# A change to a kernel

A Trainium2 kernel in raw Bass for eight cores. Each change is traced through the code before it is run; then its result is given, and at the end why.

## The inputs

From the reference program:

~~~python
kernel_name = 'mk_adaln_d1_jaxref_r8_8dbf39'
~~~

The reference program's inputs, by name, type and shape, before any split over the cores:

~~~text
L0_attn_x: float32 [8, 512, 128]
L0_attn_in_proj_w: float32 [256, 128]
L0_attn_in_proj_b: float32 [256]
L0_attn_conv_w: float32 [128, 1, 4]
L0_attn_conv_b: float32 [128]
L0_attn_A_log: float32 [128, 32]
L0_attn_B_w: float32 [32, 128]
L0_attn_B_b: float32 [32]
L0_attn_C_w: float32 [32, 128]
L0_attn_C_b: float32 [32]
L0_attn_dt_w: float32 [128, 128]
L0_attn_dt_b: float32 [128]
L0_attn_out_w: float32 [128, 128]
L0_attn_out_b: float32 [128]
L0_attn_ln_g: float32 [128]
L0_attn_ln_beta: float32 [128]
L0_ffn_Wg: float32 [128, 16]
L0_ffn_W1: float32 [16, 128, 256]
L0_ffn_b1: float32 [16, 256]
L0_ffn_W11: float32 [16, 128, 256]
L0_ffn_b11: float32 [16, 256]
L0_ffn_W2: float32 [16, 256, 128]
L0_ffn_b2: float32 [16, 128]
L0_ffn_Ws1: float32 [128, 512]
L0_ffn_bs1: float32 [512]
L0_ffn_Ws11: float32 [128, 512]
L0_ffn_bs11: float32 [512]
L0_ffn_Ws2: float32 [512, 128]
L0_ffn_bs2: float32 [128]
L0_c: float32 [8, 128]
L0_wmod: float32 [128, 768]
~~~

## The kernel

This version passes the check below. Parts that the changes do not touch are left out, as marked.

~~~python
from contextlib import ExitStack
import numpy as np
import concourse.bass as bass
from concourse import mybir
F32 = mybir.dt.float32
F32R = mybir.dt.float32r
ALU = mybir.AluOpType
ACT = mybir.ActivationFunctionType
AX = mybir.AxisListType
CORES = 8
T, D, N = 512, 128, 32
E, H, HS = 16, 256, 512
P = 128
TT = T // P
NB = 2
TB = T // NB
BT = TB // P
CHUNK = 64
KC = TB // CHUNK
DL = P // N
TILES = D // DL
G = 4
UNITS = TILES // G
SHARED = HS // H
NE = SHARED + E
MH = H // P
WE = 2 * H + MH * D + 2 * MH
XPAD, KW = 2, 4
EPS = 1e-5
EULER = 2.718281828459045
LIMIT = 10.0
HUGE = 3e38
CONST = dict(ct=P, cols=16, ident=P, win=2 * D, wdt=D, wb=P, wc=P, alog_d=N, restart=TB, wout=D, wg=E,
             lng=D, lnb=D, order=E, ysel=2 * N - DL, sel=N, alog_t=TILES)
IN_B, CONV_W, CONV_B, B_B, C_B, DT_B, OUT_B, BS2 = 0, 2, 6, 7, 8, 9, 10, 11
SIZES = [6, 7, 7, 6, 6]
FIRST = [sum(SIZES[:i]) for i in range(len(SIZES))]
NG = len(SIZES)
GM = max(SIZES)
STEPS = NB * NG
NU = STEPS * KC
HALF = NU // NB
SEG = 2 * CHUNK + 1
BRING = CRING = 3
IRING = 2
SRING = 4
GRING = 4
WE_B1, WE_B11 = WE - 2 * MH, WE - MH
EARLY_W = 0
AHEAD = 3
DEDICATED, LOWS = 4, [0, 0, 0, 1, 3]
NBIAS, LOW = NE * MH, 64
KB = LOW + NBIAS
class Chain:
    def __init__(self, eng, sem):
        self.eng, self.sem, self.n = eng, sem, 0
    def __call__(self, ins):
        ins.then_inc(self.sem, 1)
        self.n += 1
    def wait(self, but=0):
        self.eng.wait_ge(self.sem, self.n - but)
def schedule():
    def share(n, k):
        return range(-(-n * k // KC), -(-n * (k + 1) // KC))
    def sums(u):
        step, k = divmod(u, KC)
        if k < 2 and (step == 0 or step % NG == 0):
            return [("ysum", (step - 1, range(SIZES[-1]), 3, 4))] if step and k == 0 else []
        of = step - 1 if k < 2 else step
        n = SIZES[of % NG]
        out = [("ysum", (of, range(n // 2) if k % 2 == 0 else range(n // 2, n), 2 - k // 2 * 2, 4 - k // 2 * 2))]
        return out + [("ysum", (of, range(n), 2, 3))] * (k == 3 and step % NG == NG - 1)
    def unit(u, beside=(), experts=None, late=(), before_d=(), last=False):
        step, k = divmod(u, KC)
        x = experts
        out = []
        if u < HALF:
            out += [("d", u), ("seed", u)]
        else:
            if x is not None:
                out += [("hid", x)] + [("h11", x + 1)] * (x + 1 < NE)
            out += [("seed", u)]
        if u == 1:
            out += [("ub", 2), ("ub", 3)]
        elif u != 2 and u + 1 < NU:
            out += [("ub", u + 1)]
        if u > 1:
            out += [("prod", 0 if u == 2 else u - 1), ("wc", u)]
        out += sums(u)
        if x is not None and not last:
            out += [("second", x)]
        if u >= HALF:
            out += list(before_d) + [("d", u)]
        ahead = u + (2 if u < HALF - 1 else 1)
        if ahead < NU and u != HALF - 2:
            out += [("exp", ahead)]
        if u == 1:
            out += [("wc", 0), ("wc", 1)]
        out += list(beside)
        if x is not None:
            out += q(x + 2) * (x + 2 < NE) + h1(x + 4) * (x + 4 < NE)
        if k == 0:
            out += [("load_b", step + BRING - 1)] * (BRING <= step + BRING - 1 < STEPS)
        if k == KC - 1:
            out += [("load_c", step + CRING - 1)] * (CRING <= step + CRING - 1 < STEPS)
        if step + 1 < STEPS:
            n = SIZES[(step + 1) % NG]
            out += [("inv", (step + 1, j))
                    for j in (share(n, k) if step else range(AHEAD + (n - AHEAD) * max(k - 1, 0) // (KC - 1) * (k > 0),
                                                             AHEAD + (n - AHEAD) * k // (KC - 1)))]
        out += [("scan", u)]
        if u == 2:
            out += [("prod", 1)]
        if k == KC - 1 and u < HALF:
            out += [("save", u)]
        return out + list(late)
    def h1(x):
        return [("h1", x), ("act1", x)]
    def q(x):
        return [("q", x), ("gate", x)]
    def second_half(x):
        out = [("h11", x + 1)] * (NE + 1 < x + 1 < NB * NE) + [("hid", x)]
        if x + 2 < NB * NE:
            out += h1(x + 2)
        out += [("gate_t", 1)] * (x == NE + SHARED)
        out += [("second", x)] + [("acc_from", 1)] * (x == NE + SHARED) + [("acc", x - 1)] * (x > NE + SHARED)
        return out + [("lo", DEDICATED + LOWS[-1] + x - NE)] * (x - NE < NE - DEDICATED - LOWS[-1])
    items = [("exp", 0), ("ub", 0), ("steps", 1), ("exp", 1), ("ratios", 0)]
    w = EARLY_W
    for u in range(HALF):
# ... lines 131 to 152 left out
                split += 1
            items += unit(u, beside, x, last=u == NU - 1)
            x += 1
    items += [("prod", NU - 1)] + sums(NU) + [("gate_y", 1), ("res", 1)]
    rest = [[("hid", y)] + [("h11", y + 1)] * (y + 1 < NE) + [("second", y)] for y in range(x, NE)]
    mids = [[("mid0", 1), ("second", x - 1)], [("mid1", 1)], [("mid2", 1)], [("norm2", 1), ("mid3", 1)]]
    for j, m in enumerate(mids):
        items += m
        if rest:
            items += rest.pop(0)
            if not rest:
                items += [("warm", 6)]
        if j < 3:
            items += [("hi", e) for e in range(DEDICATED + 5 * j, min(DEDICATED + 5 * j + 5, NE))]
        items += [("lo", e) for e in range(DEDICATED + LOWS[j], DEDICATED + LOWS[j + 1])]
        if j == 3:
            items += [("low_h2", 1)]
    for r in rest:
        items += r
    items += [("h1", NE), ("logits", 1), ("h1", NE + 1), ("h11", NE), ("h11", NE + 1), ("mid4", 1), ("act1", NE), ("act1", NE + 1)]
    after = {NE: [("mid4b", 1)], NE + 1: [("mid5", 1), ("fin", 0)]}
    for y in range(NE, NB * NE):
        items += second_half(y) + after.get(y, [])
    items += [("acc", NB * NE - 1), ("fin", 1)]
    return items
def build(nc, x, consts, wmod, wexp, b2, out):
    items = schedule()
    with ExitStack() as ctx:
        def sb(name, cols, dt=F32, parts=P):
            return ctx.enter_context(nc.sbuf_tensor(name, [parts, cols], dt))
        def bank(name, n=1):
            return ctx.enter_context(nc.psum_tensor(name, [P, 512 * n], F32))
        def sem(name):
            return ctx.enter_context(nc.semaphore(name))
# ... lines 187 to 192 left out
        def cst(name):
            a, z = at[name]
            return cs[:, a:z]
        def col(i, rows=slice(0, P)):
            return cs[rows, at["cols"][0] + i:at["cols"][0] + i + 1]
        wmod_sb, b2_sb = sb("wmod_sb", 6 * D), sb("b2_sb", D, F32, E)
        Wall = sb("WE", NE * WE)
        W = [Wall[:, k * WE:(k + 1) * WE] for k in range(NE)]
# ... lines 201 to 206 left out
        SA, CA, SB, CB, SAB = (mc[:, i:i + 1] for i in range(5))
        gab, sgn, mag = sb("gab", 2 * D), sb("sgn", 2 * D), sb("mag", 2 * D)
        gg, gbias = sb("gg", D), sb("gbias", D)
        XG, X2 = sb("XG", T), X
        st, mv, ve, rstd, mexp = sb("st", 6 * TT), sb("mv", 2 * TT), sb("ve", TT), sb("rstd", TT), sb("mexp", TT)
        Xn, hT, hbT = sb("Xn", T), sb("hT", T), sb("hbT", T)
        XC = sb("XC", T + KW - 1)
        XS, ZG = sb("XS", T), sb("ZG", T)
# ... lines 215 to 217 left out
        BC = sb("BC", T, F32, 2 * N)
        absA, negA = sb("absA", N), sb("negA", N)
        R = [sb(f"R{b}", KC * N) for b in range(NB)]
        SC = sb("SC", N)
        DD = [sb(f"DD{i}", GM * SEG) for i in range(2)]
# ... lines 223 to 225 left out
        gt, pick = sb("gt", BT * E), sb("pick", BT * 2 * E)
# ... lines 227 to 230 left out
        gT = [sb(f"gT{b}", TB, F32, E) for b in range(NB)]
        GR = sb("GR", GRING * TB)
        acc = sb("acc", TB)
        S = [sb(f"S{i}", MH * TB) for i in range(SRING)]
        HID = [sb(f"HID{i}", MH * TB) for i in range(2)]
        fy = sb("fy", TB)
# ... lines 237 to 239 left out
        with ExitStack() as ring:
            def rows_of(name, count):
                return [ring.enter_context(nc.sbuf_tensor(f"{name}{i}", [P, GM * TB], F32)) for i in range(count)]
# ... lines 243 to 246 left out
        EB = [bank(f"e_{i}", 2) for i in range(2)]
        YSA = bank("y_sum")
        F0 = bank("f0")
        F12 = bank("f12", 2)
        F = [F0, F12[:, 0:512], F12[:, 512:1024]]
        HT_PS, XC_PS, Z_PS = F[0], [F[1], F[2]], YSA
        MOD_PS, MODR_PS, MODC_PS = EB[0][:, 0:512], F[0], F[0][:, 2 * D:2 * D + 2]
        DT_PS = [EB[1][:, 0:TB], YSA[:, 0:TB]]
        BC_PS = [EB[1][:, 512:512 + TB], YSA[:, TB:2 * TB]]
        B0_PS = F[1][:, 0:SIZES[0] * CHUNK]
        XC_PARTS = [slice(0, TB + 2 * KW), slice(TB + 2 * KW, T)]
        O_PS = [F[0], EB[0][:, 0:512]]
        H2_PS = [F[1], EB[1][:, 0:512]]
        LG_PS = [F[2], EB[0][:, 512:1024]]
        GT_PS = [F[1], EB[1][:, 0:512]]
        WARM_PS = F[2][:, 0:TB]
        YACC = [YSA[:, TB:2 * TB], EB[1][:, 512:512 + TB]]
        Y_PS = [EB[0][:, 0:TB], YSA[:, 0:TB]]
        def eb(u):
            return [EB[0], EB[1], F12][u % 3] if u < HALF else EB[u % 2]
        def eb_before(u):
            return u - (3 if u < HALF else 2)
        def h1_bank(x):
            return F[x % 2][:, :]
        def h11_bank(x):
            b, e = divmod(x, NE)
            return [F[2][:, :], EB[0][:, 512:1024]][e % 2 if b else 0]
        BCD = nc.dram_tensor("bc_rows", (NB * 2 * N, TB), F32).ap()
        GD = nc.dram_tensor("gate_rows", (E, TB), F32).ap()
        names = """g_first clipped c0_ready saved seed_ready shift_ready experts_set ld_x ld_ct ld_id ld_c1 ld_c2 ld_m1 ld_m2 dve_own act_own mexp_set d_set xc_set var_ready rstd_ready
            xn_ready xg_done sct_ready mod_ps modr_ps modc_ready hT_ps hT_ready inp_ps xc_ready z_ready
            conv_done xs_ready dt_ps bc_ps dtv_ready dte_ready dtl_ready bc_ready c_ready u_ready kap_ready r_ready
            abs_in abs_ready exp_done inv_done ub_done wc_done d_done prod_done ysum_done yg_done
            o_ps x2_ready xn2_ready h2T_ps h2T_ready lg_ps lg_read lgd_ready ex_ready gt_ready gT_ps gT_ready gd_stored
            h1_ps h11_ps a1_ready sg_ready acc_done b2_ps acc_set q_done hid_done second_done out_ready stored order_ready
            bcols_ready bsel_ready brows_ps bhi_ready brows_ready
            bias_in gab_in modb_ready pool_own b0_ps ub0_done h2H_ready h2L_ready hi_ready lo_ready lod_ready""".split()
        sems = {n: sem(n) for n in names}
# ... lines 285 to 289 left out
        def s(name):
            return sems[name]
        def blk(t, b):
            return t[:, b * TB:(b + 1) * TB]
        def tiles(ap, w=D):
            return ap.rearrange("p (j d) -> p j d", d=w)
        def where(u):
            step, k = divmod(u, KC)
            b, g = divmod(step, NG)
            return step, k, b, FIRST[g], SIZES[g]
        def inverses_before(step):
            return sum(SIZES[j % NG] for j in range(step))
        def segs(t, n):
            return t[:, 0:n * SEG].rearrange("p (n e) -> p n e", e=SEG)
        def chunk(t, n, k):
            return t[:, 0:n * TB].rearrange("p (n t) -> p n t", t=TB)[:, :, k * CHUNK:(k + 1) * CHUNK]
        def gate_tile(n):
            return GR[:, n % GRING * TB:(n % GRING + 1) * TB]
        def gate_row(eng, x):
            n = x - SHARED
            eng.wait_ge(s("sg_ready"), n - GRING + 1)
            eng.dma_start(gate_tile(n), GD[n:n + 1, :].broadcast_to([P, TB])
                         ).then_inc(g_loaded[n % GRING], 16)
        block = ctx.enter_context(nc.Block())
        @block.sync
        def _(sp):
            def consts_in(a, z, done):
                sp.dma_start(cs[:, a:z], consts[:, a:z]).then_inc(s(done), 16)
            sp.dma_start(X[:, :], x).then_inc(s("ld_x"), 16)
            consts_in(at["ident"][0], at["wdt"][0], "ld_id")
            sp.wait_ge(s("ld_x"), 16)
            consts_in(at["wdt"][0], at["wout"][0], "ld_c1")
            consts_in(at["wout"][0], loaded, "ld_c2")
            sp.dma_start(b2_sb[:, :], b2).then_inc(s("ld_c2"), 16)
            def rows(step, row0, tile):
                b, g = divmod(step, NG)
                n0, n = FIRST[g], SIZES[g]
                r0 = b * 2 * N + row0 + n0
                src = BCD[r0:r0 + n, :].rearrange("n t -> (n t)")
                return sp.dma_start(tile[:, 0:n * TB], src.unsqueeze(0).broadcast_to([P, n * TB]))
            def store_rows(b):
                sp.wait_ge(s("bc_ready"), b + 1)
                sp.dma_start(BCD[b * 2 * N:(b + 1) * 2 * N, :], blk(BC, b)).then_inc(bc_stored[b], 16)
                sp.wait_ge(bc_stored[b], 16)
            def load_w(k):
                sp.dma_start(W[k], wexp[k]).then_inc(w_loaded[k], 16)
            for k in range(EARLY_W):
                load_w(k)
            store_rows(0)
            for i in range(BRING):
                rows(i, 0, Bt[i]).then_inc(b_loaded[i], 16)
                rows(i, N, Ct[i]).then_inc(c_loaded[i], 16)
            for what, i in items:
                if what == "load_b":
                    sp.wait_ge(s("d_done"), KC * (i - BRING + 1))
                    rows(i, 0, Bt[i % BRING]).then_inc(b_loaded[i % BRING], 16)
                elif what == "load_c":
                    sp.wait_ge(s("ysum_done"), i - CRING + 1)
                    rows(i, N, Ct[i % CRING]).then_inc(c_loaded[i % CRING], 16)
                elif what == "store_rows":
                    store_rows(i)
                elif what == "load_w":
                    load_w(i)
                elif what == "load_bias":
                    sp.dma_start(bias_sb[:, :].rearrange("p (e b) -> p e b", e=NE),
                                 wexp[:, :, WE_B1:WE].rearrange("e p b -> p e b")).then_inc(s("bias_in"), 16)
                elif what == "gate" and SHARED <= i < NE - GRING:
                    gate_row(sp, i + GRING)
                elif what == "fin":
                    sp.wait_ge(s("out_ready"), i + 1)
                    sp.dma_start(blk(out, i), blk(X2, i)).then_inc(s("stored"), 16)
            sp.wait_ge(s("stored"), 16 * NB)
        @block.gpsimd
        def _(pool):
# ... lines 364 to 369 left out
            for t in DD:
                gp.memset(t[:, :], 0.0).then_inc(s("d_set"), 1)
            pool.wait_ge(s("d_set"), 2)
            for t in DD:
                gp.memset(segs(t, GM)[:, :, 0:1], HUGE).then_inc(s("d_set"), 1)
            pool.wait_ge(s("mexp_set"), 1)
            own(gp.memset(euler[:, :], EULER))
            def inv_std(n, w):
                pool.wait_ge(s("var_ready"), n + 1)
                gp.tensor_tensor(rstd[:, 0:w], ve[:, 0:w], mexp[:, 0:w], ALU.pow).then_inc(s("rstd_ready"), 1)
            inv_std(0, TT)
            pool.wait_ge(s("ld_id"), 16)
            gp.tensor_copy(y_order[:, :].rearrange("p (g u l) -> p g u l", g=G, l=DL),
                           cst("ident").rearrange("p (u g l) -> p g u l", g=G, l=DL)).then_inc(s("order_ready"), 1)
            pool.wait_ge(s("ld_c2"), 32)
            gp.tensor_scalar(experts[:, :], cst("order"), -1.0, float(E), ALU.mult, ALU.add).then_inc(s("experts_set"), 1)
            gp.tensor_tensor(bsel[:, :], cst("ident")[:, 0:NBIAS], cst("ident")[:, LOW:KB], ALU.add
                             ).then_inc(s("bsel_ready"), 1)
            for what, i in items:
# ... lines 389 to 428 left out
                elif what == "guards":
# ... lines 430 to 434 left out
                    own(gp.tensor_scalar(sgn[:, :], sgn[:, :], -1.0, None, ALU.add))
                    own.wait()
                    own(gp.tensor_tensor(gab[:, :], sgn[:, :], mag[:, :], ALU.mult))
                    own.wait()
                    own(gp.tensor_tensor(gg[:, :], gab[:, 0:D], cst("lng"), ALU.mult))
                    own(gp.tensor_tensor(gbias[:, :], gab[:, 0:D], cst("lnb"), ALU.mult))
                elif what == "bias":
                    pool.wait_ge(s("bias_in"), 16)
                    for layer in range(2):
                        for r0 in (0, LOW):
# ... lines 445 to 447 left out
                elif what == "mid4" and i:
                    pool.wait_ge(s("lgd_ready"), 2)
                    gp.tensor_tensor(ex[:, :], euler[:, :], below[:, :], ALU.pow).then_inc(s("ex_ready"), 1)
                elif what == "mid1":
                    inv_std(1 + 2 * i, BT)
                elif what == "mid2":
                    inv_std(2 + 2 * i, BT)
                    if i == 0:
                        own(gp.tensor_scalar(shift[:, :], mv[:, 0:2 * BT:2], -1.0, None, ALU.mult))
                        own.wait()
                        pool.wait_ge(s("rstd_ready"), 3)
                        gp.tensor_tensor(shift[:, :], shift[:, :], rstd[:, 0:BT], ALU.mult).then_inc(s("shift_ready"), 1)
                elif what == "lo" and i < DEDICATED:
                    pool.wait_ge(s("hi_ready"), i + 1)
                    gp.tensor_tensor(W1L[i][:, :], W[i][:, 0:2 * H], W1H[i][:, :].bitcast(F32), ALU.subtract
                                     ).then_inc(s("lo_ready"), 1)
                elif what == "gate" and i >= SHARED:
                    n = i - SHARED
                    t = tiles(S[i % SRING][:, :], TB)
                    pool.wait_ge(s("q_done"), i + 1)
                    if n < GRING:
                        pool.wait_ge(s("g_first"), 16)
                    else:
                        pool.wait_ge(g_loaded[n % GRING], 16 * (n // GRING))
                    gp.tensor_tensor(t, t, gate_tile(n).unsqueeze(1).broadcast_to([P, MH, TB]), ALU.mult
                                     ).then_inc(s("sg_ready"), 1)
        @block.tensor
        def _(pe):
# ... lines 476 to 483 left out
            for j in range(TT):
                pe.wait_ge(s("xn_ready"), j + 1)
                tr(HT_PS[:, j * P:(j + 1) * P], Xn[:, j * P:(j + 1) * P], ident).then_inc(s("hT_ps"), 1)
            for n, r in enumerate(XC_PARTS):
                pe.wait_ge(s("hT_ready"), n + 1)
# ... lines 489 to 491 left out
            def steps(b):
                pe.wait_ge(s("xs_ready"), b + 1)
                if b:
                    pe.wait_ge(s("z_ready"), 1)
                cols = blk(XS, b)
                mm(BC_PS[b][0:N, :], cst("wb")[:, 0:N], cols, start=True, stop=True)
                mm(BC_PS[b][N:2 * N, :], cst("wc")[:, 0:N], cols, start=True, stop=True).then_inc(s("bc_ps"), 1)
                mm(DT_PS[b], cst("wdt"), cols, start=True, stop=True).then_inc(s("dt_ps"), 1)
# ... lines 500 to 515 left out
            last.then_inc(s("modr_ps"), 1)
            pe.wait_ge(s("order_ready"), 1)
            def y_sum(step, states, cols, first):
                for j in states:
                    last = mm(YSA[:, cols], y_order[:, :],
                              Ct[step % CRING][:, j * TB + cols.start:j * TB + cols.stop],
                              start=first and j == 0, stop=False, skip_group_check=True)
                return last
            def first_layer(dst, x, c0):
                b, e = divmod(x, NE)
                to = [dst[:, m * TB:(m + 1) * TB] for m in range(MH)]
                if b == 0:
                    pe.wait_ge(w_loaded[e], 16)
                part = [slice(c0 + m * P, c0 + (m + 1) * P) for m in range(MH)]
                if b:
                    if e < DEDICATED:
                        pe.wait_ge(s("lo_ready"), e + 1)
                    else:
                        pe.wait_ge(s("lod_ready"), e - DEDICATED + 1)
                    for m in range(MH):
                        mm(to[m], W1H[e][:, part[m]], h2H[:, :], start=m == 0, stop=False, skip_group_check=True)
                        mm(to[m], W1L[e][:, part[m]], h2H[:, :], start=False, stop=False, skip_group_check=True)
                    if x == NE:
                        pe.wait_ge(s("h2L_ready"), 1)
                    for m in range(MH):
                        last = mm(to[m], W1H[e][:, part[m]], h2L[:, :], start=False, stop=m == MH - 1, skip_group_check=True)
                    return last
                for m in range(MH):
                    mm(to[m], brows[1 if c0 else 0][0:KB, :], bsel[0:KB, e * MH + m:e * MH + m + 1].broadcast_to([KB, TB]),
                       start=m == 0, stop=False, skip_group_check=True)
                for m in range(MH):
                    last = mm(to[m], W[e][:, part[m]], h2T[b][:, :], start=False, stop=m == MH - 1, skip_group_check=True)
                return last
            def second(x):
                b, e = divmod(x, NE)
                if e == 0:
                    for j in range(BT):
                        mm(YACC[b][:, j * D:(j + 1) * D], col(BS2).broadcast_to([P, P]), ident, start=b > 0 and j == 0,
                           stop=False, skip_group_check=True)
                if e == SHARED:
                    pe.wait_ge(s("gT_ready"), b + 1)
                    for j in range(BT):
                        last = mm(YACC[b][:, j * D:(j + 1) * D], gT[b][:, j * P:(j + 1) * P], b2_sb[:, :], start=False,
                                  stop=b > 0 and j == BT - 1, skip_group_check=True)
                    last.then_inc(s("b2_ps"), 1)
                alone = b > 0 and e >= SHARED
                to = Y_PS[e % 2] if alone else YACC[b]
                if alone and e < SHARED + 2:
                    pe.wait_ge(s("out_ready"), 1)
                elif alone:
                    pe.wait_ge(s("acc_done"), BT * (e - SHARED - 1))
                pe.wait_ge(s("hid_done"), x + 1)
                for m in range(MH):
                    for j in range(BT):
                        last = mm(to[:, j * D:(j + 1) * D], HID[x % 2][:, m * TB + j * P:m * TB + (j + 1) * P],
                                  W[e][:, 2 * H + m * D:2 * H + (m + 1) * D], start=alone and m == 0 and j == 0,
                                  stop=(alone or e == NE - 1) and m == MH - 1, skip_group_check=True)
                last.then_inc(s("second_done"), 1)
            for what, i in items:
                if what == "ysum":
# ... lines 576 to 586 left out
                elif what == "res":
                    if i == 0:
                        pe.wait_ge(s("brows_ready"), 2)
                    else:
                        pe.wait_ge(s("prod_done"), NU - 1)
                    for j in range(BT):
                        cols = slice(j * P, (j + 1) * P)
# ... lines 594 to 602 left out
                elif what == "mid3":
# ... lines 604 to 606 left out
                        last = tr(H2_PS[i][:, cols], X2n[:, cols], ident)
                    last.then_inc(s("h2T_ps"), 1)
                    if i:
                        for _ in range(4):
                            mm(WARM_PS, ident, blk(hbT, 1), start=True, stop=True)
                        pe.wait_ge(s("h2H_ready"), 1)
                elif what == "logits":
                    pe.wait_ge(s("h2T_ready"), i + 1)
# ... lines 615 to 629 left out
                elif what == "h1":
# ... lines 631 to 635 left out
                    if i == 1:
                        pe.wait_ge(s("gT_ready"), 1)
                    elif 2 <= i < NE + 2:
                        pe.wait_ge(s("q_done"), min(i - 1, NE))
                    elif i >= 2:
                        pe.wait_ge(s("a1_ready"), i - 1)
                    first_layer(h1_bank(i), i, 0).then_inc(s("h1_ps"), 1)
                elif what == "h11":
                    if i == 0:
                        pe.wait_ge(s("lg_read"), BT)
                    elif i <= NE:
                        pe.wait_ge(s("hid_done"), i)
                    else:
                        if i == NE + 1:
                            pe.wait_ge(s("lg_read"), BT * NB)
                        pe.wait_ge(s("hid_done"), i - 1)
                    first_layer(h11_bank(i), i, H).then_inc(s("h11_ps"), 1)
                elif what == "second":
                    second(i)
                elif what == "warm":
                    for _ in range(i):
                        mm(WARM_PS, ident, blk(hbT, 1), start=True, stop=True)
        @block.scalar
        def _(act):
            A = nc.scalar.activation
# ... lines 661 to 673 left out
            for n, r in enumerate(XC_PARTS):
                act.wait_ge(s("inp_ps"), n + 1)
                A(XC[:, XPAD + r.start:XPAD + r.stop], XC_PS[n][:, r], ACT.Identity, bias=col(IN_B)).then_inc(s("xc_ready"), 1)
            A(hbT[:, :], HT_PS[:, :], ACT.Identity, scale=CA, bias=SAB).then_inc(s("hT_ready"), 1)
            def xs(b):
                act.wait_ge(s("conv_done"), b + 1)
                A(blk(XS, b), blk(XS, b), ACT.Silu).then_inc(s("xs_ready"), 1)
            def soft(b):
                act.wait_ge(s("dtv_ready"), b + 1)
                A(blk(DT, b), blk(DT, b), ACT.Exp).then_inc(s("dte_ready"), 1)
                act.wait_ge(s("dte_ready"), b + 1)
                A(blk(DT, b), blk(DT, b), ACT.Ln, bias=1.0).then_inc(s("dtl_ready"), 1)
            def ratios(b):
                act.wait_ge(s("kap_ready"), b + 1)
                for k in range(0 if b else 1, KC):
                    last = A(R[b][:, k * N:(k + 1) * N], (negA if b else absA)[:, :], ACT.Exp,
                             scale=kap[:, b * KC + k:b * KC + k + 1])
                last.then_inc(s("r_ready"), 1)
# ... lines 692 to 702 left out
            for what, i in items:
# ... lines 704 to 744 left out
                elif what == "hi":
                    if i == DEDICATED:
                        act.wait_ge(s("prod_done"), NU)
                        act.wait_ge(s("ysum_done"), STEPS)
                    nc.scalar.copy(W1H[i][:, :], W[i][:, 0:2 * H]).then_inc(s("hi_ready"), 1)
                elif what == "norm2" and i == 0:
                    act.wait_ge(s("shift_ready"), 1)
# ... lines 752 to 764 left out
                elif what == "gate_t":
                    act.wait_ge(s("gT_ps"), i + 1)
                    nc.scalar.copy(gT[i][:, :], GT_PS[i][0:E, TB:2 * TB]).then_inc(s("gT_ready"), 1)
                    if i == 0:
                        act.wait_ge(s("gT_ready"), 1)
                        act.dma_start(GD[:, :], gT[0][:, :]).then_inc(s("gd_stored"), 16)
                elif what == "acc_from":
                    act.wait_ge(s("b2_ps"), 2)
                    nc.scalar.copy(acc[:, :], YACC[i]).then_inc(s("acc_set"), 1)
                elif what == "brows":
                    act.wait_ge(s("brows_ps"), 1)
                    for layer in range(2):
                        last = nc.scalar.copy(brows[layer][0:KB, :], F[0][0:KB, layer * P:(layer + 1) * P])
                    last.then_inc(s("bhi_ready"), 1)
                elif what == "act1":
                    b, e = divmod(i, NE)
                    if i >= SRING:
                        act.wait_ge(s("hid_done"), i - SRING + 1)
                    act.wait_ge(s("h1_ps"), i + 1)
                    if b == 0:
                        A(S[i % SRING][:, :], h1_bank(i), ACT.Tanh, scale=0.5).then_inc(s("a1_ready"), 1)
                    else:
                        for m in range(MH):
                            last = A(S[i % SRING][:, m * TB:(m + 1) * TB], h1_bank(i)[:, m * TB:(m + 1) * TB], ACT.Silu,
                                     bias=W[e][:, WE_B1 + m:WE_B1 + m + 1])
                        last.then_inc(s("a1_ready"), 1)
        @block.vector
        def _(dve):
            V = nc.vector
            own = Chain(dve, s("dve_own"))
            def stats(src, n, w):
                for j in range(w):
                    own(V.bn_stats(st[:, 6 * j:6 * j + 6], src[:, j * P:(j + 1) * P]))
                own.wait()
                for j in range(w):
                    own(V.bn_aggr(mv[:, 2 * j:2 * j + 2], st[:, 6 * j:6 * j + 6]))
                own.wait()
                V.tensor_scalar(ve[:, 0:w], mv[:, 1:2 * w:2], EPS, None, ALU.add).then_inc(s("var_ready"), 1)
# ... lines 803 to 819 left out
            def conv(b):
                y = blk(XS, b)
                def tap(k):
                    return XC[:, b * TB + k:b * TB + k + TB]
                own(V.tensor_scalar(y, tap(0), col(CONV_W), col(CONV_B), ALU.mult, ALU.add))
                for k in range(1, KW):
                    own.wait()
                    ins = V.scalar_tensor_tensor(out=y, in0=tap(k), scalar=col(CONV_W + k), in1=y,
                                                 op0=ALU.mult, op1=ALU.add)
                    if k < KW - 1:
                        own(ins)
                ins.then_inc(s("conv_done"), 1)
            def steps(b):
                dve.wait_ge(s("bc_ps"), b + 1)
                if b:
                    dve.wait_ge(s("dt_ps"), b + 1)
                V.tensor_scalar(blk(BC, b), BC_PS[b][0:2 * N, :], bcb[0:2 * N, :], None, ALU.add
                                ).then_inc(s("bc_ready"), 1)
                dve.wait_ge(s("dt_ps"), b + 1)
                V.tensor_scalar(blk(DT, b), DT_PS[b], col(DT_B), 0.0, ALU.add, ALU.min
                                ).then_inc(s("dtv_ready"), 1)
            def sums(b):
                dt, c, c0, m = blk(DT, b), blk(CC, b), blk(C0, b), CHUNK // 2 - 1
                dve.wait_ge(s("dtl_ready"), b + 1)
                own(V.tensor_scalar(dt, dt, 0.001, 0.2, ALU.max, ALU.min))
                own.wait()
                own(V.tensor_tensor_scan(c0, cst("restart"), dt, 0.0, ALU.mult, ALU.add))
                own.wait()
                c, c0 = (v.rearrange("p (k t) -> p k t", k=KC) for v in (c, c0))
                V.tensor_tensor(c, c0, c0[:, :, m:m + 1].broadcast_to([P, KC, CHUNK]), ALU.subtract
                                ).then_inc(s("c_ready"), 1)
                V.scalar_tensor_tensor(out=blk(U, b), in0=dt, scalar=-1.0 / LIMIT, in1=blk(XS, b),
                                       op0=ALU.mult, op1=ALU.mult).then_inc(s("u_ready"), 1)
                dve.wait_ge(s("c_ready"), b + 1)
                ka = kap[:, b * KC:(b + 1) * KC]
                V.scalar_tensor_tensor(out=ka[:, 1:KC], in0=c[:, 0:KC - 1, CHUNK - 1], scalar=-1.0,
                                       in1=c0[:, 1:KC, m], op0=ALU.mult, op1=ALU.subtract).then_inc(s("kap_ready"), 1)
# ... lines 857 to 862 left out
            def pairs(ap):
                return ap.rearrange("p (j k) -> p j k", j=BT)[:, :, 0:2].unsqueeze(3).broadcast_to([P, BT, 2, E])
            for what, i in items:
# ... lines 866 to 885 left out
                elif what == "d":
# ... lines 887 to 889 left out
                    if i:
                        dve.wait_ge(s("ub_done"), i)
                    V.tensor_tensor(d, e, chunk(Bt[step % BRING], n, k) if i else d, ALU.mult).then_inc(s("d_done"), 1)
                elif what == "scan":
                    step, k, b, n0, n = where(i)
                    own.wait()
                    dve.wait_ge(s("d_done"), i + 1)
                    e = eb(i)[:, 0:n * SEG]
                    own(V.tensor_tensor_scan(e, DD[i % 2][:, 0:n * SEG], e, 0.0, ALU.subtract, ALU.min))
                elif what == "save":
                    step, k, b, n0, n = where(i)
                    own.wait()
                    V.tensor_copy(SC[:, n0:n0 + n], segs(eb(i), n)[:, :, SEG - 1]).then_inc(s("saved"), 1)
                elif what == "prod":
                    step, k, b, n0, n = where(i)
                    dve.wait_ge(s("wc_done"), i + 1)
                    own.wait()
                    r = chunk(Ct[step % CRING], n, k)
                    V.tensor_tensor(r, segs(eb(i), n)[:, :, 2:SEG:2], r, ALU.mult).then_inc(s("prod_done"), 1)
                elif what == "steps":
                    steps(i)
                elif what == "sums":
                    dve.wait_ge(s("clipped"), 1)
                    V.tensor_tensor_scan(blk(C0, i), cst("restart"), blk(DT, i), 0.0, ALU.mult, ALU.add).then_inc(s("c0_ready"), 1)
                elif what == "lo" and i >= DEDICATED:
                    dve.wait_ge(s("hi_ready"), i + 1)
                    V.tensor_tensor(W1L[i][:, :], W[i][:, 0:2 * H], W1H[i][:, :].bitcast(F32), ALU.subtract
                                    ).then_inc(s("lod_ready"), 1)
# ... lines 918 to 933 left out
                elif what == "mid2":
                    own.wait()
                    dve.wait_ge(s("rstd_ready"), 2 + 2 * i)
                    for j in range(BT):
# ... lines 938 to 980 left out
                elif what == "hid":
# ... lines 982 to 987 left out
                    elif e >= SHARED:
                        dve.wait_ge(s("sg_ready"), e - SHARED + 1)
                    else:
                        dve.wait_ge(s("q_done"), i + 1)
                    if b == 0:
                        V.scalar_tensor_tensor(out=HID[i % 2][:, :], in0=h11_bank(i), scalar=0.5, in1=S[i % SRING][:, :],
                                               op0=ALU.mult, op1=ALU.mult).then_inc(s("hid_done"), 1)
                    else:
                        for m in range(MH):
                            r = slice(m * TB, (m + 1) * TB)
                            last = V.scalar_tensor_tensor(out=HID[i % 2][:, r], in0=h11_bank(i)[:, r],
                                                          scalar=W[e][:, WE_B11 + m:WE_B11 + m + 1], in1=S[i % SRING][:, r],
                                                          op0=ALU.add, op1=ALU.mult)
                        last.then_inc(s("hid_done"), 1)
                elif what == "bias_low":
                    dve.wait_ge(s("bhi_ready"), 1)
# ... lines 1004 to 1006 left out
                elif what == "acc":
                    e = i - NE
                    dve.wait_ge(s("second_done"), i + 1)
                    if e == SHARED:
                        dve.wait_ge(s("gt_ready"), 2)
                        dve.wait_ge(s("acc_set"), 1)
                    else:
                        dve.wait_ge(s("acc_done"), BT * (e - SHARED))
                    for j in range(BT):
                        r = slice(j * D, (j + 1) * D)
                        V.scalar_tensor_tensor(out=acc[:, r], in0=Y_PS[e % 2][:, r],
                                               scalar=gt[:, j * E + e - SHARED:j * E + e - SHARED + 1],
                                               in1=acc[:, r], op0=ALU.mult, op1=ALU.add
                                               ).then_inc(s("acc_done"), 1)
                elif what == "fin":
                    dve.wait_ge(s("second_done"), NE * (i + 1))
                    if i:
                        dve.wait_ge(s("acc_done"), BT * E)
                    y = acc[:, :] if i else YACC[0]
                    own(V.tensor_tensor(tiles(fy[:, :]), tiles(y), gab[:, D:2 * D].unsqueeze(1).broadcast_to([P, BT, D]),
                                        ALU.mult))
                    own.wait()
                    V.tensor_tensor(blk(X2, i), fy[:, :], blk(X2, i), ALU.add).then_inc(s("out_ready"), 1)
def kernel(**inputs):
    import concourse.bacc as bacc
    from concourse.bass_utils import run_bass_kernel_spmd
    arrays, shared = lay_out(inputs)
    nc = bacc.Bacc("TRN2", target_bir_lowering=False, num_devices=CORES)
    program(nc, {**arrays[0], **shared})
    r = run_bass_kernel_spmd(nc, [{**a, **shared} for a in arrays], core_ids=list(range(CORES)))
    ys = [r.results[c]["out_0"].reshape(P, TT, D).transpose(1, 0, 2).reshape(T, D) for c in range(CORES)]
    return np.stack(ys)
def program(nc, arrays):
    aps = {k: nc.dram_tensor(k, v.shape, mybir.dt.from_np(v.dtype), kind="ExternalInput").ap()
           for k, v in arrays.items()}
    out = nc.dram_tensor("out_0", (P, T), F32, kind="ExternalOutput").ap()
    build(nc, aps["in_x"], aps["in_consts"], aps["in_wmod"], aps["in_wexp"], aps["in_b2"], out)
def lay_out(inputs):
    g = {k: np.asarray(v) for k, v in inputs.items()}
    def a(name):
        return g["L0_attn_" + name]
    def f(name):
        return g["L0_ffn_" + name]
    def row(v):
        return np.broadcast_to(v[None, :], (P, v.shape[0]))
    def hidden_cols(v):
        return v.reshape(MH, P).T
# ... lines 1054 to 1057 left out
    cols[:, B_B] = np.tile(a("B_b"), DL)
    cols[:, C_B] = np.tile(a("C_b"), DL)
# ... lines 1060 to 1077 left out
    for c in range(CORES):
        parts = dict(
            win=np.concatenate([win[:, 0:D], win[:, D:][:, y_rows]], axis=1), wdt=a("dt_w").T, wb=np.tile(a("B_w").T, (1, DL)), wc=np.tile(a("C_w").T, (1, DL)),
            wout=a("out_w").T[y_rows], wg=f("Wg"), ident=np.eye(P, dtype=np.float32), ct=np.tile(g["L0_c"][c][:, None], (1, P)),
            alog_d=a("A_log"), alog_t=alog_t, cols=cols, lng=row(a("ln_g")), lnb=row(a("ln_beta")), ysel=ysel,
            order=row(np.arange(E, 0, -1).astype(np.float32)), restart=row(restart),
            sel=np.tile(np.eye(N, dtype=np.float32), (P // N, 1)))
# ... lines 1085 to 1089 left out
~~~

## The check

Each version is built for the chip and then run in the instruction-level simulator with its race detector on. The run must end, and the outputs must be finite and agree with the reference within bounds. A version can fail by a data race, a semaphore race, a deadlock, NaN or inf, wrong values, a read of memory that it has not written, or a refusal by the build. The simulator fills memory that was never written with NaN and refuses most reads of bytes that still belong to an earlier tile.

## Change 1, to the kernel above

~~~diff
--- before.py
+++ after.py
@@ -48,7 +48,7 @@
 WE_B1, WE_B11 = WE - 2 * MH, WE - MH
 EARLY_W = 0
 AHEAD = 3
-DEDICATED, LOWS = 4, [0, 0, 0, 1, 3]
+DEDICATED, LOWS, LOW_FROM = 4, 2, 2
 NBIAS, LOW = NE * MH, 64
 KB = LOW + NBIAS
 class Chain:
@@ -122,9 +122,11 @@
         out = [("h11", x + 1)] * (NE + 1 < x + 1 < NB * NE) + [("hid", x)]
         if x + 2 < NB * NE:
             out += h1(x + 2)
-        out += [("gate_t", 1)] * (x == NE + SHARED)
-        out += [("second", x)] + [("acc_from", 1)] * (x == NE + SHARED) + [("acc", x - 1)] * (x > NE + SHARED)
-        return out + [("lo", DEDICATED + LOWS[-1] + x - NE)] * (x - NE < NE - DEDICATED - LOWS[-1])
+        e = x - NE
+        out += [("gate_t", 1)] * (e == 4) + [("b2", 1)] * (e == 5)
+        out += [("second", x)] + [("acc", x - 1)] * (e > SHARED) + [("acc_shared", 1)] * (e == 7)
+        low = DEDICATED + LOWS + e - LOW_FROM
+        return out + [("lo", low)] * (DEDICATED + LOWS <= low < NE)
     items = [("exp", 0), ("ub", 0), ("steps", 1), ("exp", 1), ("ratios", 0)]
     w = EARLY_W
     for u in range(HALF):
@@ -153,27 +155,15 @@
                 split += 1
             items += unit(u, beside, x, last=u == NU - 1)
             x += 1
-    items += [("prod", NU - 1)] + sums(NU) + [("gate_y", 1), ("res", 1)]
+    items += [("prod", NU - 1), ("res", 1)] + sums(NU) + [("gate_y", 1)]
     rest = [[("hid", y)] + [("h11", y + 1)] * (y + 1 < NE) + [("second", y)] for y in range(x, NE)]
-    mids = [[("mid0", 1), ("second", x - 1)], [("mid1", 1)], [("mid2", 1)], [("norm2", 1), ("mid3", 1)]]
-    for j, m in enumerate(mids):
-        items += m
-        if rest:
-            items += rest.pop(0)
-            if not rest:
-                items += [("warm", 6)]
-        if j < 3:
-            items += [("hi", e) for e in range(DEDICATED + 5 * j, min(DEDICATED + 5 * j + 5, NE))]
-        items += [("lo", e) for e in range(DEDICATED + LOWS[j], DEDICATED + LOWS[j + 1])]
-        if j == 3:
-            items += [("low_h2", 1)]
-    for r in rest:
-        items += r
+    groups = [("hi", e) for e in range(DEDICATED, NE)]
+    items += [("mid0", 1), ("second", x - 1)] + rest[0] + groups[:5] + [("mid1", 1)] + groups[5:10] + [("mid2", 1), ("warm", 2)]
+    items += rest[1] + groups[10:] + [("norm2", 1)] + [("lo", DEDICATED + j) for j in range(LOWS)] + [("mid3", 1), ("low_h2", 1)]
     items += [("h1", NE), ("logits", 1), ("h1", NE + 1), ("h11", NE), ("h11", NE + 1), ("mid4", 1), ("act1", NE), ("act1", NE + 1)]
-    after = {NE: [("mid4b", 1)], NE + 1: [("mid5", 1), ("fin", 0)]}
+    after = {NE + 1: [("mid5", 1)], NE + 2: [("fin", 0)], NB * NE - 1: [("rest", 1), ("last", 1)]}
     for y in range(NE, NB * NE):
         items += second_half(y) + after.get(y, [])
-    items += [("acc", NB * NE - 1), ("fin", 1)]
     return items
 def build(nc, x, consts, wmod, wexp, b2, out):
     items = schedule()
@@ -278,7 +268,7 @@
             conv_done xs_ready dt_ps bc_ps dtv_ready dte_ready dtl_ready bc_ready c_ready u_ready kap_ready r_ready
             abs_in abs_ready exp_done inv_done ub_done wc_done d_done prod_done ysum_done yg_done
             o_ps x2_ready xn2_ready h2T_ps h2T_ready lg_ps lg_read lgd_ready ex_ready gt_ready gT_ps gT_ready gd_stored
-            h1_ps h11_ps a1_ready sg_ready acc_done b2_ps acc_set q_done hid_done second_done out_ready stored order_ready
+            h1_ps h11_ps a1_ready sg_ready acc_done b2_ps shared_done q_done hid_done second_done out_ready stored order_ready
             bcols_ready bsel_ready brows_ps bhi_ready brows_ready
             bias_in gab_in modb_ready pool_own b0_ps ub0_done h2H_ready h2L_ready hi_ready lo_ready lod_ready""".split()
         sems = {n: sem(n) for n in names}
@@ -355,7 +345,7 @@
                                  wexp[:, :, WE_B1:WE].rearrange("e p b -> p e b")).then_inc(s("bias_in"), 16)
                 elif what == "gate" and SHARED <= i < NE - GRING:
                     gate_row(sp, i + GRING)
-                elif what == "fin":
+                elif what in ("fin", "last"):
                     sp.wait_ge(s("out_ready"), i + 1)
                     sp.dma_start(blk(out, i), blk(X2, i)).then_inc(s("stored"), 16)
             sp.wait_ge(s("stored"), 16 * NB)
@@ -457,8 +447,10 @@
                         own.wait()
                         pool.wait_ge(s("rstd_ready"), 3)
                         gp.tensor_tensor(shift[:, :], shift[:, :], rstd[:, 0:BT], ALU.mult).then_inc(s("shift_ready"), 1)
-                elif what == "lo" and i < DEDICATED:
+                elif what == "lo" and not DEDICATED <= i < DEDICATED + LOWS:
                     pool.wait_ge(s("hi_ready"), i + 1)
+                    if i >= DEDICATED:
+                        pool.wait_ge(s("hid_done"), NE + i + 1 - DEDICATED - LOWS + LOW_FROM)
                     gp.tensor_tensor(W1L[i][:, :], W[i][:, 0:2 * H], W1H[i][:, :].bitcast(F32), ALU.subtract
                                      ).then_inc(s("lo_ready"), 1)
                 elif what == "gate" and i >= SHARED:
@@ -530,6 +522,8 @@
                 if b:
                     if e < DEDICATED:
                         pe.wait_ge(s("lo_ready"), e + 1)
+                    elif e >= DEDICATED + LOWS:
+                        pe.wait_ge(s("lo_ready"), e + 1 - LOWS)
                     else:
                         pe.wait_ge(s("lod_ready"), e - DEDICATED + 1)
                     for m in range(MH):
@@ -546,18 +540,20 @@
                 for m in range(MH):
                     last = mm(to[m], W[e][:, part[m]], h2T[b][:, :], start=False, stop=m == MH - 1, skip_group_check=True)
                 return last
+            def shared_bias(b):
+                pe.wait_ge(s("gT_ready"), b + 1)
+                for j in range(BT):
+                    last = mm(YACC[b][:, j * D:(j + 1) * D], gT[b][:, j * P:(j + 1) * P], b2_sb[:, :], start=False,
+                              stop=b > 0 and j == BT - 1, skip_group_check=True)
+                last.then_inc(s("b2_ps"), 1)
             def second(x):
                 b, e = divmod(x, NE)
                 if e == 0:
                     for j in range(BT):
                         mm(YACC[b][:, j * D:(j + 1) * D], col(BS2).broadcast_to([P, P]), ident, start=b > 0 and j == 0,
                            stop=False, skip_group_check=True)
-                if e == SHARED:
-                    pe.wait_ge(s("gT_ready"), b + 1)
-                    for j in range(BT):
-                        last = mm(YACC[b][:, j * D:(j + 1) * D], gT[b][:, j * P:(j + 1) * P], b2_sb[:, :], start=False,
-                                  stop=b > 0 and j == BT - 1, skip_group_check=True)
-                    last.then_inc(s("b2_ps"), 1)
+                if e == SHARED and b == 0:
+                    shared_bias(0)
                 alone = b > 0 and e >= SHARED
                 to = Y_PS[e % 2] if alone else YACC[b]
                 if alone and e < SHARED + 2:
@@ -607,7 +603,7 @@
                         last = tr(H2_PS[i][:, cols], X2n[:, cols], ident)
                     last.then_inc(s("h2T_ps"), 1)
                     if i:
-                        for _ in range(4):
+                        for _ in range(2):
                             mm(WARM_PS, ident, blk(hbT, 1), start=True, stop=True)
                         pe.wait_ge(s("h2H_ready"), 1)
                 elif what == "logits":
@@ -652,6 +648,8 @@
                     first_layer(h11_bank(i), i, H).then_inc(s("h11_ps"), 1)
                 elif what == "second":
                     second(i)
+                elif what == "b2":
+                    shared_bias(i)
                 elif what == "warm":
                     for _ in range(i):
                         mm(WARM_PS, ident, blk(hbT, 1), start=True, stop=True)
@@ -768,9 +766,6 @@
                     if i == 0:
                         act.wait_ge(s("gT_ready"), 1)
                         act.dma_start(GD[:, :], gT[0][:, :]).then_inc(s("gd_stored"), 16)
-                elif what == "acc_from":
-                    act.wait_ge(s("b2_ps"), 2)
-                    nc.scalar.copy(acc[:, :], YACC[i]).then_inc(s("acc_set"), 1)
                 elif what == "brows":
                     act.wait_ge(s("brows_ps"), 1)
                     for layer in range(2):
@@ -911,7 +906,7 @@
                 elif what == "sums":
                     dve.wait_ge(s("clipped"), 1)
                     V.tensor_tensor_scan(blk(C0, i), cst("restart"), blk(DT, i), 0.0, ALU.mult, ALU.add).then_inc(s("c0_ready"), 1)
-                elif what == "lo" and i >= DEDICATED:
+                elif what == "lo" and DEDICATED <= i < DEDICATED + LOWS:
                     dve.wait_ge(s("hi_ready"), i + 1)
                     V.tensor_tensor(W1L[i][:, :], W[i][:, 0:2 * H], W1H[i][:, :].bitcast(F32), ALU.subtract
                                     ).then_inc(s("lod_ready"), 1)
@@ -1009,21 +1004,39 @@
                     dve.wait_ge(s("second_done"), i + 1)
                     if e == SHARED:
                         dve.wait_ge(s("gt_ready"), 2)
-                        dve.wait_ge(s("acc_set"), 1)
                     else:
                         dve.wait_ge(s("acc_done"), BT * (e - SHARED))
                     for j in range(BT):
                         r = slice(j * D, (j + 1) * D)
-                        V.scalar_tensor_tensor(out=acc[:, r], in0=Y_PS[e % 2][:, r],
-                                               scalar=gt[:, j * E + e - SHARED:j * E + e - SHARED + 1],
-                                               in1=acc[:, r], op0=ALU.mult, op1=ALU.add
-                                               ).then_inc(s("acc_done"), 1)
+                        gate = gt[:, j * E + e - SHARED:j * E + e - SHARED + 1]
+                        if e == SHARED:
+                            V.tensor_scalar(acc[:, r], Y_PS[e % 2][:, r], gate, None, ALU.mult).then_inc(s("acc_done"), 1)
+                        else:
+                            V.scalar_tensor_tensor(out=acc[:, r], in0=Y_PS[e % 2][:, r], scalar=gate, in1=acc[:, r],
+                                                   op0=ALU.mult, op1=ALU.add).then_inc(s("acc_done"), 1)
+                elif what == "acc_shared":
+                    dve.wait_ge(s("b2_ps"), 2)
+                    dve.wait_ge(s("acc_done"), BT * (7 - SHARED))
+                    own(V.tensor_tensor(acc[:, :], YACC[1], acc[:, :], ALU.add))
+                    own.wait()
+                elif what == "rest":
+                    dve.wait_ge(s("acc_done"), BT * (E - 1))
+                    own(V.tensor_tensor(tiles(fy[:, :]), tiles(acc[:, :]), gab[:, D:2 * D].unsqueeze(1).broadcast_to([P, BT, D]),
+                                        ALU.mult))
+                    own.wait()
+                    own(V.tensor_tensor(blk(X2, i), fy[:, :], blk(X2, i), ALU.add))
+                    own.wait()
+                elif what == "last":
+                    dve.wait_ge(s("second_done"), NB * NE)
+                    for j in range(BT):
+                        r = slice(j * D, (j + 1) * D)
+                        own(V.scalar_tensor_tensor(out=fy[:, r], in0=Y_PS[(NE - 1) % 2][:, r], scalar=gt[:, j * E + E - 1:j * E + E],
+                                                   in1=gab[:, D:2 * D], op0=ALU.mult, op1=ALU.mult))
+                    own.wait()
+                    V.tensor_tensor(blk(X2, i), fy[:, :], blk(X2, i), ALU.add).then_inc(s("out_ready"), 1)
                 elif what == "fin":
                     dve.wait_ge(s("second_done"), NE * (i + 1))
-                    if i:
-                        dve.wait_ge(s("acc_done"), BT * E)
-                    y = acc[:, :] if i else YACC[0]
-                    own(V.tensor_tensor(tiles(fy[:, :]), tiles(y), gab[:, D:2 * D].unsqueeze(1).broadcast_to([P, BT, D]),
+                    own(V.tensor_tensor(tiles(fy[:, :]), tiles(YACC[i]), gab[:, D:2 * D].unsqueeze(1).broadcast_to([P, BT, D]),
                                         ALU.mult))
                     own.wait()
                     V.tensor_tensor(blk(X2, i), fy[:, :], blk(X2, i), ALU.add).then_inc(s("out_ready"), 1)
~~~

### Trace

1. The hunks, in order.
- Constants: `LOWS` becomes the scalar 2, and `LOW_FROM = 2` is new.
- `second_half`: `gate_t` moves to e=4, `b2` comes at e=5, `acc_shared` at e=7, and the `lo` placement changes. Semaphores touched include gT_ready, b2_ps, lo_ready.
- Tail of `schedule`: `res` goes before the last sums, `warm` becomes 2 and moves, rest[1] moves after `mid2`, `mid4b` leaves `after`, `fin` 0 moves to NE+2, and `rest`/`last` are new.
- Names: acc_set is replaced by shared_done.
- sync: `last` also stores X2.
- Pool: `lo` for i≥6, with a hid_done wait.
- PE: the lo_ready wait for e≥6, `shared_bias`, 2 warm matmuls in `mid3`, items `b2` and `warm`.
- ACT: `acc_from` is removed.
- DVE: `lo` for 4 and 5 only; `acc`, `acc_shared`, `rest`, `last`, `fin`.

2. Constants. SHARED = 512//256 = 2, NE = 18, TB = 256, KC = 4, STEPS = 10, NU = 40, HALF = 20. For `lo`, low = 4+2+e−2 = e+4, kept for 6..17, so e = 2..13. The range `hi` 4..17 holds 14 items, split 5+5+4. All indices are covered.

3. Do lo_ready counts still match? Pool increments for 0..3, then for 6..17, so i=6 gives 5 and i=17 gives 16. PE waits `e + 1 - LOWS`: 5 for e=6, 11 for e=12, 16 for e=17. DVE gives lod_ready 1 and 2 for 4 and 5, and PE waits 1 and 2. These agree.

4. Can the new Pool wait close a cycle? For i=6 it is hid_done ≥ 18+6+1−4−2+2 = 21, which is hid of x=20 (e=2). The consumer h1(24) is issued in second_half(22), after h11(21) and second(20). For i=17 the wait is 32, hid(31), while h1(35) is issued in second_half(33). hid(k) needs only h11(k), already issued. No cycle arises. W1L operands keep the form of the Pool path for i<4, and hi_ready orders them behind the `prod_done`/`ysum_done` waits of `hi` 4.

5. `res` 1 moved before the last sums. It waits `prod_done` ≥ 39. prod runs 0,1,2,…, so 39 covers unit 38, in EB[0]. O_PS[1] is EB[0][:,0:512]; unit 39 sits in EB[1]. The wait therefore still covers the destination bank. The matmul lines are left out; the printed wait does not name yg_done.

6. How long is `rest`? A unit with expert x emits q(x+2); the remaining experts need q(16) and q(17) emitted, and rest items contain no q. So the last unit's x is at least 15 and rest has at most two entries. The new code indexes rest[0] and rest[1], so a build that gets through has x = 16: rest[0] = hid 16, h11 17, second 16; rest[1] = hid 17, second 17 (no h11, since 18 < 18 is false). The line that sets the first x is left out.

7. Does moving `warm` keep its bank free? Old order: rest[0], hi, mid1, rest[1], then `("warm", 6)`. PE reached warm only after second(17), whose `pe.wait_ge(s("hid_done"), x + 1)` is hid_done ≥ 18. New order: `... rest[0] + groups[:5] + [("mid1", 1)] + groups[5:10] + [("mid2", 1), ("warm", 2)]`, then `rest[1]`.
The bank: `WARM_PS = F[2][:, 0:TB]`, with F[2] = F12[:,512:1024], columns 0..255. The other user at this place: `h11_bank` returns `[F[2][:, :], EB[0][:, 512:1024]][e % 2 if b else 0]`; for x=17, b=0, so F[2]. first_layer for h11(17) writes columns 0..511 of F[2], m=0 in 0..255.
So PE issues h11(17) into F[2], second(16), then two warm matmuls with `start=True` into F[2][:,0:256]. DVE reads `in0=h11_bank(i)` in hid(17), which lies after mid1 and mid2 in its own stream.

8. Is there any wait that puts hid(17) before warm? The `warm` handler has only the `mm(WARM_PS, ident, blk(hbT, 1), ...)` loop. The waits before it on PE are h11(17): hid_done ≥ 17, and second(16): hid_done ≥ 17; both mean hid(16). For any left-out PE handler of mid1 or mid2, a wait on hid(17) itself would demand an explicit count that the printed code first gives in second(17), later. Nothing orders the DVE read after the PE write.
In the other direction, hid(17) waits for an h11_ps count (lines left out), which says nothing about warm. The pair of PE write and DVE read on one bank is unordered. The Trainium skill's PSUM page says that a TensorE write and a VectorE read of one bank and quadrant at the same time is an error, and that a first matmul overwrites. With PE ahead, half of expert 17's second projection would be replaced by a row copy of hbT, so values are wrong as well; the unordered access itself holds on every schedule.

9. The 2 warm matmuls in `mid3` write F[2] also, but after second(17) with hid_done ≥ 18. That place closes.

10. acc path. At e=3, `acc` 20 (e=2) uses tensor_scalar to initialise acc, so no unwritten read. `acc_shared` at e=7 comes after acc(24), e=6: acc_done = 2·5 = 10, matching `BT * (7 - SHARED)`. b2_ps 2 is given by `b2` at e=5, before it on PE. `own.wait()` orders the next acc. `rest` waits 2·15 = 30: acc of e=2..16. `last` waits second_done 36 and reads Y_PS[1], the bank of e=17; gt column j·16+15 is right. fy is guarded by own.wait.

11. `fin` 0 after second_half(20): second(20) waits out_ready 1; DVE reaches fin 0 after hid(20), which needs only h11(20). No cycle. gate_t at e=4 precedes the b2 wait on gT_ready 2.

12. `("mid4b", 1)` is no longer emitted. Its handler, if it exists, is left out, so whether gt_ready 2 still comes cannot be settled here; if it mattered, it would show later in the run than step 7.

13. Ranking: the warm matmuls against hid(17)'s read of F[2] come first in time and are unordered on every schedule; wrong values would be the consequence, and a missing mid4b a later, uncertain one. The forecast is a report of a data race on bank F[2].

Verdict before the run: it fails with a data race (chance of passing: 5 in 100).

### Result

The version failed with a data race.

~~~text
PsumBankConflict: PSUM bank conflict (core 0): DVE READ(f12) and the earlier PE WRITE(f12) both use PSUM bank 7, partitions 0-31, and nothing orders them: the earlier instruction is PE instruction #412 and engine DVE is only synchronized with PE instructions through #406.
Prior Instruction I-1139 :  PE Matmult out=[dt.float32@f12_set+512:[[1024, 128], [1, 256]]] in=[dt.float32@hbT_set+256:[[512, 128], [1, 256]], dt.float32@cs_set+144:[[1616, 128], [1, 128]]] start_tensor_calc=True stop_tensor_calc=True tile_size=(128, 128) tile_position=(0, 0) 
Current Instruction I-3025 : DVE TensorScalarPtr wait:S[sg_ready]>=16 out=[dt.float32@HID1_set:[[512, 128], [1, 512]]] in=[dt.float32@f12_set+512:[[1024, 128], [1, 512]], 0.5, dt.float32@S1_set:[[512, 128], [1, 512]]] op0=AluOpType.mult reverse0=False op1=AluOpType.mult reverse1=False apply_transpose=False is_tensor_scalar_addr=False is_scalar_tensor_tensor=True is_tensor_tensor_scan=False negate_second_output=False  update:S[hid_done]++1
~~~

## Trying a fix

Steps 7 and 8 found it: PE #412, a warm matmul, writes columns 0 to 255 of `F[2]` (f12+512, bank 7), and DVE's hid(17) reads that bank, synchronized only through PE #406. The warm item must follow second(17), whose `hid_done` wait reaches 18.

~~~diff
--- before.py
+++ after.py
@@ -159,6 +159,6 @@
     rest = [[("hid", y)] + [("h11", y + 1)] * (y + 1 < NE) + [("second", y)] for y in range(x, NE)]
     groups = [("hi", e) for e in range(DEDICATED, NE)]
-    items += [("mid0", 1), ("second", x - 1)] + rest[0] + groups[:5] + [("mid1", 1)] + groups[5:10] + [("mid2", 1), ("warm", 2)]
-    items += rest[1] + groups[10:] + [("norm2", 1)] + [("lo", DEDICATED + j) for j in range(LOWS)] + [("mid3", 1), ("low_h2", 1)]
+    items += [("mid0", 1), ("second", x - 1)] + rest[0] + groups[:5] + [("mid1", 1)] + groups[5:10] + [("mid2", 1)]
+    items += rest[1] + [("warm", 2)] + groups[10:] + [("norm2", 1)] + [("lo", DEDICATED + j) for j in range(LOWS)] + [("mid3", 1), ("low_h2", 1)]
     items += [("h1", NE), ("logits", 1), ("h1", NE + 1), ("h11", NE), ("h11", NE + 1), ("mid4", 1), ("act1", NE), ("act1", NE + 1)]
     after = {NE + 1: [("mid5", 1)], NE + 2: [("fin", 0)], NB * NE - 1: [("rest", 1), ("last", 1)]}
~~~

PE reaches the warm matmuls only after second(17) has waited for `hid_done` 18, so every DVE read of expert 17's `F[2]` result is finished. No semaphore count changes. The remaining risk is a fault that the first stop hid: `mid4b` is no longer scheduled and its handler, if it exists, is left out. The moved `fin`, `b2` and `acc_shared` trace clean in the printed lines. Chance of passing: 77 in 100.

The patched version passed the check.

The run confirms that the check accepts the new order; the patched version was not run on a chip. The patch cures the fault. It gives up their place between `mid2` and `rest[1]`, which the change had chosen, and keeps the count of 2. Sending them to a bank with no pending read would keep that place. The doubt about the `mid4b` handler was a guess at left-out lines.

## Why change 1 failed

The rule is that accesses of two different engines to the same PSUM bank and quadrant need an order between them, and the PE queue alone gives none toward DVE. Here the warm write must come after DVE's read, because it overwrites what DVE reads. It comes from the PSUM page of the Trainium skill. Before the change, `("warm", 6)` stood after the last `rest` entry, so the wait in `second(17)` protected `F[2]`.

On a chip the harm would depend on timing: the hardware does not arbitrate accesses to the same bank, and a warm matmul landing before DVE's read replaces half of h11(17).

The trace in hindsight. The forecast was right, by the real cause. Steps 7 and 8 decided it. Step 1 lists `warm` among the PE items that the change touches; the PE hunk only adds `b2` and shows the `warm` handler as unchanged context. Steps 4 and 11 overstate one point: `hid` does not need only h11, since its instruction also reads `S[i % SRING]`, which act1 writes. That act1 is issued earlier, so the conclusion that no cycle arises stands. Step 6 could not see the left-out line that sets the first x and reached x = 16 from the indexing of rest[0] and rest[1]; HID1 and sg_ready 16 in I-3025 fit x = 17 as the last expert of the first half. Step 5 (the `res` matmuls) and step 12 (the `mid4b` handler) rested on left-out lines. The patched version also emits no `mid4b` and keeps `res` early, yet passes, so in the simulator neither doubt is a fault.

To carry over. When filler matmuls move earlier in a schedule, find the bank they write and the other engines' accesses to it, and check that waits still order the matmuls against each of those accesses.
